# A change to a kernel

A Trainium2 kernel in raw Bass. Each change is traced through the code before it is run; then its result is given, and at the end why.

## The inputs

The reference program's inputs, by name, type and shape:

~~~text
x: float32 [32, 256, 256]
ctx_1024: float32 [32, 77, 256]
mask_1xSxS2_ff0: float32 [1, 256, 77]
g_xattn: float32 [2]
g_ffn: float32 [2]
L0_xattn_kernel_q: float32 [1, 1, 256, 256]
L0_xattn_kernel_k: float32 [1, 1, 256, 256]
L0_xattn_kernel_v: float32 [1, 1, 256, 256]
L0_xattn_bias_q: float32 [256]
L0_xattn_bias_k: float32 [256]
L0_xattn_bias_v: float32 [256]
L0_ffn_k0: bool [512, 1024]
L0_ffn_k1: bool [1024, 1024]
L0_ffn_k2: bool [1024, 256]
L0_ffn_s0: float32 []
L0_ffn_s1: float32 []
L0_ffn_s2: float32 []
L1_xattn_Wq: float32 [256, 256]
L1_xattn_Wkv: float32 [32, 256]
L1_xattn_Wc: float32 [256, 256]
L1_ffn_gate_w: float32 [256, 64]
L1_ffn_shared_gate_w: float32 [256, 1]
L1_ffn_shared_gate_up_w: float32 [256, 1024]
L1_ffn_shared_down_w: float32 [512, 256]
L1_ffn_expert_gate_up_w: float32 [64, 256, 256]
L1_ffn_expert_down_w: float32 [64, 128, 256]
~~~

## The kernel

This version passes the check below. Parts that the changes do not touch are left out, as marked.

~~~python
from contextlib import ExitStack
import numpy as np
import concourse.bass as bass
from concourse import mybir
F32 = mybir.dt.float32
F16 = mybir.dt.float16
BF16 = mybir.dt.bfloat16
I32 = mybir.dt.int32
U32 = mybir.dt.uint32
U8 = mybir.dt.uint8
ALU = mybir.AluOpType
ACT = mybir.ActivationFunctionType
AX = mybir.AxisListType.X
P = 128
NB, S, D = 32, 256, 256
S2 = 77
T2, C2 = S // P, D // P
F = 1024
FK = F // P
H, DH = 16, 16
HC = P // DH
HB = HC // 2
VW = DH + 1
E, IE, IS, CAP, TOPK = 64, 128, 512, 128, 8
SK = IS // P
NT = NB * S
XR = D + E
EPS = 1e-5
WS = 64.0
HS = 1.0 / 32
NEG = -1e30
XD = 4
GUESS = float(0x5F3759DF - (2 ** 23 + 2 ** 31) // 2)
def w(eng, sem, value):
    if isinstance(value, int) and value <= 0:
        return
    eng.wait_ge(sem, value)
class Many:
    def __init__(self, sem, per):
        self.sem, self.per = sem, per
    def nth(self, j, b):
        return b * self.per + j + 1
class Steps:
    def __init__(self, eng, sem, per):
        self.eng, self.sem, self.per = eng, sem, per
    def start(self, b):
        self.base, self.k = b * self.per, 0
# ... lines 48 to 51 left out
    def wait(self):
        self.eng.wait_ge(self.sem, self.base + self.k)
    def end(self):
        assert self.k == self.per, (self.k, self.per)
def build(nc, x, ctxT, maskT, g_xattn, g_ffn, wq0, wk0, wv0, bq0, bk0, bv0, k0, k1, k2, s0, s1, s2,
          wqT1, wkvT1, wcT1, gates_w, sgu_w, sdown_w, egu_w, edown_w, out, xrows, table):
    es = ExitStack()
    with es:
        def sb(name, shape, dt=F32):
            return es.enter_context(nc.sbuf_tensor(name, shape, dt))
        def sem(name):
            return es.enter_context(nc.semaphore(name))
        def sems(name, n):
            return [sem(f"{name}{i}") for i in range(n)]
        def many(name, per):
            return Many(sem(name), per)
        bank = [es.enter_context(nc.psum_tensor(f"bank{i}", [P, 512], F32)) for i in range(2)]
        ps_lg = es.enter_context(nc.psum_tensor("ps_lg", [P, 2, 512], F32))
        ps_pt0 = es.enter_context(nc.psum_tensor("ps_pt0", [P, 512], F32))
        ps_m = es.enter_context(nc.psum_tensor("ps_m", [P, 512], F32))
        ps_tr = es.enter_context(nc.psum_tensor("ps_tr", [P, 512], F32))
        ps_yo = es.enter_context(nc.psum_tensor("ps_yo", [P, 512], F32))
        ps_pt = [ps_pt0, ps_yo]
        ps_turned = [ps_tr, ps_tr, ps_pt0, ps_tr, ps_tr]
        ps_eg = [ps_tr, ps_m]
        def two(ap):
            return ap[:, :].rearrange("p (a n) -> p a n", a=2)
        ident = sb("ident", [P, P])
        ones16 = sb("ones16", [P, P], F16)
# ... lines 81 to 87 left out
        tokf = sb("tokf", [P, T2])
        toki = sb("toki", [P, T2], I32)
        sent = sb("sent", [E, CAP], I32)
        sc = sb("sc", [P, 16])
        G0X, F0, G1X, G1F = (sc[:, i:i + 1] for i in range(4))
        raw = sb("raw", [P, 7])
        tg = sb("tg", [P, 4])
# ... lines 95 to 102 left out
        VN = D + DH
# ... lines 104 to 184 left out
        x4 = sb("x4", [P, T2, D])
        slots_row = sb("slots_row", [E, CAP], I32)
        slots_f = sb("slots_f", [E, CAP])
        ids = sb("ids", [P, E], I32)
        gid = [sb(f"gid{i}", [P, 1], I32) for i in range(XD)]
        aid = [sb(f"aid{i}", [P, 1], I32) for i in range(XD)]
        xg = [sb(f"xg{i}", [P, XR]) for i in range(XD)]
        ew_h = [sb(f"ew{i}_h", [P, 3, D], F16) for i in range(XD)]
        ew_l = [sb(f"ew{i}_l", [P, 3, D], F16) for i in range(XD)]
        ew = [sb(f"ew{i}", [P, 3, D]) for i in range(2)]
        eg_h = [sb(f"eg{i}_h", [P, C2, P], F16) for i in range(2)]
        eg_l = [sb(f"eg{i}_l", [P, C2, P], F16) for i in range(2)]
        eth = [sb(f"eth{i}", [P, P]) for i in range(2)]
        ega = [sb(f"ega{i}", [P, P]) for i in range(2)]
        eac = [sb(f"eac{i}", [P, P]) for i in range(2)]
        ea_h = [sb(f"ea{i}_h", [P, P], F16) for i in range(2)]
        ea_l = [sb(f"ea{i}_l", [P, P], F16) for i in range(2)]
        ewt = [sb(f"ewt{i}", [P, 1]) for i in range(XD)]
        ey = [sb(f"ey{i}", [P, D]) for i in range(2)]
        consts = sem("consts")
        consts2 = sem("consts2")
        split_in, bools_in = sems("split_in", 10), sems("bools_in", 3)
# ... lines 207 to 212 left out
        table_dma = sem("table_dma")
# ... lines 214 to 237 left out
        cp_rdy, pos_ev, slots_ok, scattered, xr_out = (sem(n) for n in ("cp_rdy", "pos_ev", "slots_ok", "scattered", "xr_out"))
        gu_rdy, gu_th, gu_ac, gu_dve = many("gu_rdy", 4), many("gu_th", 4), many("gu_ac", 4), sem("gu_dve")
        ac_hi, ac_lo = many("ac_hi", 4), many("ac_lo", 4)
        dn_rdy, x4_ok, x4_out, tok_ok = sem("dn_rdy"), sem("x4_ok"), sem("x4_out"), sem("tok_ok")
        e_x, e_w = sems("e_x", XD), sems("e_w", 2)
        ids_in, ids_f, ids_t, ids_ok, e_gid, e_aid, e_out = (
            sem(n) for n in ("ids_in", "ids_f", "ids_t", "ids_ok", "e_gid", "e_aid", "e_out"))
        e_wh, e_wl, e_tr, e_trh, e_trl, e_gu, e_th, e_ga = (
            sem(n) for n in ("e_wh", "e_wl", "e_tr", "e_trh", "e_trl", "e_gu", "e_th", "e_ga"))
        e_ac, e_ach, e_acl, e_dn, e_wt, e_y = (sem(n) for n in ("e_ac", "e_ach", "e_acl", "e_dn", "e_wt", "e_y"))
        def each_expert(eng, step):
            for e in range(XD):
                step(e, e)
            with eng.Fori(1, E // XD - 1) as i:
                for u in range(XD):
                    step(i * XD + u, u)
            for e in range(E - XD, E):
                step(e, e % XD)
        def within(e, ahead):
            return not isinstance(e, int) or 0 <= e + ahead < E
        def fold(ap):
# ... lines 259 to 278 left out
        FOR_A, FOR_C, FOR_D = range(0, 5), range(5, 8), range(8, 10)
# ... lines 280 to 284 left out
        def _(sp):
            def load_split(k):
                src, dst = splits[k][:2]
                sp.dma_start(dst, src).then_inc(split_in[k], 16)
# ... lines 289 to 298 left out
            def store_rows(b):
                sp.wait_ge(ch_ok, b + 1)
                sp.wait_ge(ln_nm[3], b + 1)
                sp.dma_start(xrows[bass.ds(b * S, S)].rearrange("(t p) n -> p t n", p=P), xr[:, :, :]).then_inc(xr_out, 16)
            def store_x4(b):
                sp.wait_ge(x4_ok, b + 1)
                sp.dma_start(out[bass.ds(b * S, S)].rearrange("(t p) n -> p t n", p=P), x4[:, :, :]).then_inc(x4_out, 16)
# ... lines 306 to 318 left out
            for k in FOR_C:
                load_split(k)
            sp.wait_ge(consts, 1)
            sp.dma_start(table.rearrange("(e c) o -> e (c o)", c=CAP), sent[:, :]).then_inc(table_dma, 16)
            sp.wait_ge(consts2, 25)
            sp.dma_start(out[NT:NT + CAP], xg[0][:, 0:D]).then_inc(table_dma, 16)
            sp.wait_ge(bools_ok, 1)
            load_split(9)
            sp.wait_ge(bools_ok, 2)
            load_split(8)
            load_x(1)
# ... lines 330 to 343 left out
            for b in range(NB - 4, NB):
                store_x4(b)
                store_rows(b)
            sp.wait_ge(scattered, 16 * T2 * TOPK * NB)
            sp.dma_start(slots_row[:, :], table.rearrange("(e c) o -> e (c o)", c=CAP)).then_inc(ids_in, 16)
            def load_weights(e, u):
                w(sp, e_wl, e - 1)
                sp.dma_start(ew[u % 2][:, 0:2, :], egu_w[bass.ds(e, 1)].rearrange("o (c p) n -> p (o c) n", p=P)).then_inc(e_w[u % 2], 16)
                sp.dma_start(ew[u % 2][:, 2, :], edown_w[bass.ds(e, 1)].rearrange("o p n -> p (o n)")).then_inc(e_w[u % 2], 16)
            each_expert(sp, load_weights)
            sp.wait_ge(e_out, 16 * E)
        @block.gpsimd
        def _(pool):
            g = nc.gpsimd
            g.iota(sent[:, :], pattern=[[1, CAP]], base=NT, channel_multiplier=0).then_inc(consts, 1)
            g.memset(ident[:, :], 0.0).then_inc(consts2, 1)
            g.memset(before16[:, :], 1.0).then_inc(consts2, 1)
            g.memset(row0[:, :], 1.0).then_inc(consts2, 1)
            g.memset(headmask[:, :], 1.0).then_inc(consts2, 1)
# ... lines 363 to 374 left out
            g.iota(iota_k[:, :], pattern=[[1, S2]], base=0, channel_multiplier=0,
                   allow_small_or_imprecise_dtypes=True).then_inc(consts2, 1)
            g.iota(ebase[:, :], pattern=[[-CAP, E]], base=NT, channel_multiplier=0,
                   allow_small_or_imprecise_dtypes=True).then_inc(consts2, 1)
            g.iota(tokf[:, :], pattern=[[P, T2]], base=-S, channel_multiplier=1,
                   allow_small_or_imprecise_dtypes=True).then_inc(consts2, 1)
            g.memset(ones16[:, :], 1.0).then_inc(consts2, 1)
            g.memset(pad_in[:, :], 0.0).then_inc(consts2, 1)
            g.memset(threehalf[:, :], 1.5).then_inc(consts2, 1)
            g.memset(carry[:, :], 0.0).then_inc(consts2, 1)
            g.memset(ctx_h[:, :, :], 0.0).then_inc(consts2, 1)
            g.memset(ctx_l[:, :, :], 0.0).then_inc(consts2, 1)
            for rows in xg:
                g.memset(rows[:, :], 0.0).then_inc(consts2, 1)
            g.memset(vc_h[:, :], 0.0).then_inc(consts2, 1)
            g.memset(vc_l[:, :], 0.0).then_inc(consts2, 1)
            g.memset(pool_pad[:, :], 0.0).then_inc(consts2, 1)
            pool.wait_ge(consts2, 25)
            def plain(site):
                return g.tensor_tensor(pool_pad[:, site:site + 1], pad_in[:, :], pad_in[:, :], ALU.mult)
            def split_ctx(b):
# ... lines 396 to 433 left out
            def keep_x1(b):
                pool.wait_ge(x1_ok, b + 1)
                w(pool, x2_ok, b)
                if not isinstance(b, int):
                    plain(2)
                g.tensor_copy(x1_kept[:, :, :], x1[:, :, :]).then_inc(x1_copied, 1)
# ... lines 440 to 464 left out
            def rows(n, last=False):
                take_ctx(n)
                if not last:
                    split_ctx(n + 1)
                    ln_norm(n + 1)
                take_keys(n)
# ... lines 471 to 475 left out
            rows(1)
            keep_x1(2)
            rows(2)
            pool.wait_ge(table_dma, 32)
            scatter(0)
            keep_x1(3)
            with pool.Fori(3, NB - 1) as n:
# ... lines 483 to 490 left out
            def gather(e, u):
                pool.wait_ge(e_gid, e + 1)
                w(pool, e_tr, e - XD + 1)
                w(pool, e_wt, e - XD + 1)
                if not isinstance(e, int):
                    plain(3).then_inc(pad_ok, 1)
                g.indirect_dma_start(
                    out=xg[u][:, :], out_offset=None, in_=xrows,
                    in_offset=bass.IndirectOffsetOnAxis(ap=gid[u][:, 0:1], axis=0),
                    bounds_check=NT - 1, oob_is_err=False).then_inc(e_x[u], 16)
            def add_out(e, u):
                pool.wait_ge(e_y, e + 1)
                pool.wait_ge(e_aid, e + 1)
                w(pool, e_out, 16 * e)
                if not isinstance(e, int):
                    plain(4).then_inc(pad_ok, 1)
                g.indirect_dma_start(
                    out=out, out_offset=bass.IndirectOffsetOnAxis(ap=aid[u][:, 0:1], axis=0),
                    in_=ey[u % 2][:, :], in_offset=None, bounds_check=NT + CAP - 1, oob_is_err=True,
                    compute_op=ALU.add).then_inc(e_out, 16)
            g.memset(pool_pad[:, 3:5], 0.0).then_inc(pad_ok, 2)
            for e in range(XD - 1):
                gather(e, e)
            def step(e, u):
                if not isinstance(e, int):
                    pool.wait_ge(pad_ok, 2 * (e - XD + 1))
                if within(e, XD - 1):
                    gather(e + XD - 1, (u - 1) % XD)
                if within(e, -1):
                    add_out(e - 1, (u - 1) % XD)
# ... lines 521 to 523 left out
        def _(act):
            a = nc.scalar
            def split_high(ks):
                for k in ks:
# ... lines 528 to 533 left out
                    else:
                        a.activation(hi, landed, ACT.Copy, scale=WS).then_inc(setup_hi, 1)
            split_high(FOR_A)
            act.wait_ge(small_dma, 16 * 9)
            a.activation(tg[:, :], raw[:, 0:4], ACT.Tanh).then_inc(gates_tanh, 1)
            act.wait_ge(consts2, 25)
            def ln_norm(i, b, src, dst):
                act.wait_ge(ln_cf[i], b + 1)
                for t in range(T2):
                    ins = a.activation(dst[:, t, 0:D], src[:, t, :], ACT.Identity, bias=nb[i][:, t:t + 1], scale=rs[i][:, t:t + 1])
                ins.then_inc(ln_nm[i], 1)
# ... lines 545 to 601 left out
            def d_gu(j, b):
                act.wait_ge(gu_rdy.sem, gu_rdy.nth(j, b))
                w(act, gu_ac.sem, gu_ac.nth(j, b - 1))
                a.activation(th[:, j, :], bank[j % 2][:, 0:S], ACT.Tanh, scale=0.5 / WS).then_inc(gu_th.sem, 1)
# ... lines 606 to 609 left out
            def first(n, c, m, d):
                if n is not None:
                    w(act, l1_rdy.sem, l1_rdy.nth(3, n - 1))
                    b_l0(0, n)
                    b_l0(1, n)
                if c is not None:
                    tr_high(2, c, xt_h[2])
                if n is not None:
                    b_l0(2, n)
                    b_l0(3, n)
                if c is not None:
                    c_qp(c)
                if n is not None:
                    b_l1(0, n)
                if c is not None:
                    c_exp(0, c)
                if n is not None:
                    b_l1(1, n)
                for r in range(4):
                    if c is not None:
                        c_pt(2 * r, c)
                        c_pt(2 * r + 1, c)
                        if r < 3:
                            c_exp(r + 1, c)
                    if n is not None and r == 1:
                        b_l1(2, n)
                    if m is not None and r == 1:
                        tr_high(0, m, xt_h[0])
                if n is not None:
                    b_l1(3, n)
            def second(n, c, m, d):
                if m is not None:
                    a_q(m)
                if c is not None:
                    tr_high(4, c, at_h)
                if m is not None:
                    a_kv(m)
                    a_vals(m)
                    a_s(m)
                    a_sv(m)
                if c is not None:
                    w(act, xr_out, 16 * c)
                    ln_norm(3, c, x3, xr)
                    tr_high(3, c, xt_h[3])
                    d_gu(0, c)
                if m is not None:
                    ln_norm(1, m, x1, xn[1])
                if c is not None:
                    d_gu(1, c)
                if m is not None:
                    tr_high(1, m, xt_h[1])
                if c is not None:
                    d_ac(0, c)
                    d_ac(1, c)
                    d_gu(2, c)
                    d_route(c)
                    d_gu(3, c)
                    d_ac(2, c)
                    d_ac(3, c)
                if n is not None:
                    ln_norm(2, n, x2, xn[2])
# ... lines 671 to 685 left out
            first(None, NB - 1, None, NB - 2)
            second(None, NB - 1, None, NB - 2)
            first(None, None, None, NB - 1)
            def split_weights(e, u):
                act.wait_ge(e_w[u % 2], (e - u % 2) * 16 + 32)
                w(act, e_dn, e - XD + 1)
                a.activation(ew_h[u][:, :, :], ew[u % 2][:, :, :], ACT.Copy, scale=WS).then_inc(e_wh, 1)
            def rows_high(e, u):
                act.wait_ge(e_tr, e + 1)
                w(act, e_gu, e - 1)
                a.activation(eg_h[u % 2][:, :, :], ps_eg[u % 2][:, 0:D].rearrange("p (c n) -> p c n", c=C2), ACT.Copy).then_inc(e_trh, 1)
            def expert(e, u):
                if within(e, 1):
                    rows_high(e + 1, (u + 1) % XD)
                act.wait_ge(e_gu, e + 1)
                w(act, e_ga, e - 1)
                a.activation(eth[u % 2][:, :], bank[u % 2][:, 0:P], ACT.Tanh, scale=0.5 / WS).then_inc(e_th, 1)
                act.wait_ge(e_ac, e + 1)
                w(act, e_dn, e - 1)
                a.activation(ea_h[u % 2][:, :], eac[u % 2][:, :], ACT.Copy).then_inc(e_ach, 1)
                if within(e, 2):
                    split_weights(e + 2, (u + 2) % XD)
            split_weights(0, 0)
            split_weights(1, 1)
            rows_high(0, 0)
            each_expert(act, expert)
        @block.tensor
        def _(pe):
            mm = nc.tensor.matmul
            def three(out_, parts, start=True, stop=True):
                seq = [(sh, mh) for sh, sl, mh, ml in parts] + [(sh, ml) for sh, sl, mh, ml in parts] \
                    + [(sl, mh) for sh, sl, mh, ml in parts]
                for i, (s_, m_) in enumerate(seq):
                    ins = mm(out_, s_, m_, start=(start and i == 0), stop=(stop and i == len(seq) - 1))
                return ins
# ... lines 721 to 865 left out
            def d_gu(j, b):
                if j < 2:
                    w(pe, l1_lo.sem, l1_lo.nth(2 + j, b + 1 if not isinstance(b, int) else min(b + 1, NB - 1)))
                else:
                    pe.wait_ge(gu_ac.sem, gu_ac.nth(j - 2, b))
                for i in range(2):
                    m = i * SK + j
                    ins = three(two(bank[j % 2])[:, i, :],
                                [(gu_h[:, c, m * P:(m + 1) * P], gu_l[:, c, m * P:(m + 1) * P], xt_h[3][:, c, :], xt_l[3][:, c, :]) for c in range(C2)])
                ins.then_inc(gu_rdy.sem, 1)
# ... lines 876 to 951 left out
            def second(n, c, m, d):
                if m is not None:
                    if c is not None:
                        pe.wait_ge(z_ok.sem, z_ok.nth(3, c))
                        pe.wait_ge(pt_lo_ok.sem, pt_lo_ok.nth(6, c))
                    a_q(m)
                if c is not None:
                    if d is not None:
                        pe.wait_ge(pos_ev, d + 1)
                    c_att(c)
                if m is not None:
                    a_kv(m)
                    a_vals(m)
                if c is not None:
                    c_wc(c)
                if m is not None:
                    a_s(m)
                if n is not None:
                    b_l2(0, n)
                if m is not None:
                    a_sv(m)
                if n is not None:
                    b_l2(1, n)
                if c is not None:
                    pe.wait_ge(tr_lo[4], c + 1)
                    transposes(3, c, xr)
                    if m is not None:
                        pe.wait_ge(vp_ev, m + 1)
                    d_route(c)
                    d_gu(0, c)
                    d_gu(1, c)
                if m is not None:
                    if c is not None:
                        pe.wait_ge(tr_lo[3], c + 1)
                    else:
                        pe.wait_ge(tr_lo[0], m + 1)
                    transposes(1, m, xn[1])
                if c is not None:
                    d_gu(2, c)
                    d_gu(3, c)
            pe.wait_ge(consts2, 25)
            pe.wait_ge(setup_lo, 5)
            first(None, None, 0, None)
            second(None, None, 0, None)
# ... lines 996 to 1013 left out
            pe.wait_ge(tr_lo[3], NB)
            pe.wait_ge(pos_ev, NB)
            pe.wait_ge(gu_ac.sem, gu_ac.nth(3, NB - 1))
            pe.wait_ge(ids_f, 1)
            nc.tensor.transpose(ps_yo[:, 0:E], slots_f[:, :], ident[0:E, 0:E]).then_inc(ids_t, 1)
            def rows_turned(e, u):
                pe.wait_ge(e_x[u], (e - u) * (16 // XD) + 16)
                w(pe, e_trl, e - 1)
                for c in range(C2):
                    ins = nc.tensor.transpose(ps_eg[u % 2][:, c * P:(c + 1) * P], xg[u][:, c * P:(c + 1) * P], ident[:, :])
                ins.then_inc(e_tr, 1)
            def down(e, u):
                pe.wait_ge(e_acl, e + 1)
                w(pe, e_y, e - 1)
                three(ps_lg[:, u % 2, 0:D], [(ea_h[u % 2][:, :], ea_l[u % 2][:, :], ew_h[u][:, 2, :], ew_l[u][:, 2, :])]).then_inc(e_dn, 1)
            def expert(e, u):
                if within(e, 1):
                    rows_turned(e + 1, (u + 1) % XD)
                pe.wait_ge(e_trl, e + 1)
                pe.wait_ge(e_wl, e + 1)
                w(pe, e_ac, e - 1)
                for g_ in range(2):
                    cc = slice(g_ * IE, (g_ + 1) * IE)
                    ins = three(bank[u % 2][:, g_ * P:(g_ + 1) * P],
                                [(ew_h[u][:, c, cc], ew_l[u][:, c, cc], eg_h[u % 2][:, c, :], eg_l[u % 2][:, c, :]) for c in range(C2)])
                ins.then_inc(e_gu, 1)
                if within(e, -1):
                    down(e - 1, (u - 1) % XD)
            rows_turned(0, 0)
            each_expert(pe, expert)
            down(E - 1, (E - 1) % XD)
        @block.vector
        def _(dve):
            v = nc.vector
            ln_chain = [Steps(dve, ln_dve[i], 10 if i else 3) for i in range(4)]
            def plain(site):
                v.memset(dve_pad[:, site:site + 1], 0.0)
# ... lines 1051 to 1064 left out
            def do(ins):
                setup.did(ins)
            def fold_gates():
# ... lines 1068 to 1082 left out
                do(v.tensor_scalar(G1X, tg[:, 1:2], 1 / WS, None, ALU.mult))
                do(v.tensor_scalar(G1F, tg[:, 3:4], 0.5 / WS, None, ALU.mult))
                do(v.tensor_scalar(sc[:, 6:7], sg[:, 1:2], 2.0 * HS, None, ALU.mult))
                do(v.tensor_scalar(sc[:, 7:8], tg[:, 3:4], 1 / WS, None, ALU.mult))
                setup.wait()
            def from_bools(k):
                dve.wait_ge(bools_in[k], 16)
                if k == 0:
                    do(v.tensor_tensor(wb0[:, :, :], byte_rows(0)[:, 0:C2, :], byte_rows(0)[:, C2:4, :], ALU.subtract))
                    setup.wait()
                    ins = v.tensor_scalar(wb0[:, :, :], wb0[:, :, :], sg[:, 0:1], None, ALU.mult)
                    setup.end()
                elif k == 1:
                    ins = v.tensor_scalar(wb1[:, :, :], byte_rows(1), 0.5, sc[:, 6:7], ALU.subtract, ALU.mult)
                else:
                    ins = v.tensor_scalar(wb2[:, :, :], byte_rows(2), 2.0, 1.0, ALU.mult, ALU.subtract)
                ins.then_inc(bools_ok, 1)
# ... lines 1100 to 1143 left out
            def tr_low(i, b, lo, hi):
                dve.wait_ge(tr_hi[i], b + 1)
                v.tensor_tensor(lo[:, :, :], two(ps_turned[i]), hi[:, :, :], ALU.subtract).then_inc(tr_lo[i], 1)
# ... lines 1147 to 1288 left out
            def d_gu(j, b):
                dve.wait_ge(gu_th.sem, gu_th.nth(j, b))
                two_ = two(bank[j % 2])
                v.scalar_tensor_tensor(ga[:, j, :], th[:, j, :], 1.0, two_[:, 0, :], ALU.add, ALU.mult).then_inc(gu_dve, 1)
                dve.wait_ge(gu_dve, 4 * b + j + 1)
                v.scalar_tensor_tensor(ac[:, j, :], ga[:, j, :], 0.5 / (WS * WS), two_[:, 1, :], ALU.mult, ALU.mult).then_inc(gu_ac.sem, 1)
# ... lines 1295 to 1305 left out
            def first(n, c, m, d):
                if n is not None:
                    b_l0(0, n)
                    b_l0(1, n)
                if c is not None:
                    tr_low(2, c, xt_l[2], xt_h[2])
                if n is not None:
                    b_l0(2, n)
                    b_l0(3, n)
                if c is not None:
                    c_qp(c)
                if c is not None:
                    c_argmax(c)
                if d is not None:
                    d_x4(d)
                if c is not None:
                    c_counts(c)
                if d is not None:
                    d_choose(d)
                if n is not None:
                    b_l1(0, n)
                if c is not None:
                    c_max(0, c)
                if m is not None:
                    ln_first(m)
                if n is not None:
                    b_l1(1, n)
                for r in range(4):
                    if m is not None and r == 2:
                        tr_low(0, m, xt_l[0], xt_h[0])
                    if c is not None:
                        if r < 3:
                            c_max(r + 1, c)
                        c_pt(2 * r, c)
                        c_pt(2 * r + 1, c)
                    if n is not None and r == 1:
                        b_l1(2, n)
                    if c is not None:
                        c_norm(r, c)
                    if d is not None and r == 2:
                        d_pos(d)
                if n is not None:
                    b_l1(3, n)
                if d is not None:
                    d_slots(d)
            def second(n, c, m, d):
                if c is not None:
                    tr_low(4, c, at_l, at_h)
                if m is not None:
                    a_v(m)
                if c is not None:
                    c_x3(c)
                    ln_sums(3, c, x3, x3_ok)
                    ln_guess(3)
                if m is not None:
                    a_l(m)
                if c is not None:
                    ln_coef(3)
                def beside_second_norm():
                    parts = []
                    if c is not None:
                        parts.append(lambda: tr_low(3, c, xt_l[3], xt_h[3]))
                    if n is not None:
                        parts.append(lambda: b_x2(n))
                        parts.append(lambda: ln_sums(2, n, x2, x2_ok))
                    return parts
                if m is not None:
                    a_x1(m)
                    ln_sums(1, m, x1, x1_ok)
                    ln_guess(1)
                    ln_coef(1, beside_second_norm())
                else:
                    for part in beside_second_norm():
                        part()
                if c is not None:
                    d_gu(0, c)
                if n is not None:
                    ln_guess(2)
                if c is not None:
                    d_gu(1, c)
                if m is not None:
                    tr_low(1, m, xt_l[1], xt_h[1])
                if c is not None:
                    d_max(c)
                    d_ac(0, c)
                beside = [] if c is None else [lambda: d_gu(2, c), lambda: d_ac(1, c), lambda: d_gu(3, c)]
                if n is not None:
                    ln_coef(2, beside)
                else:
                    for part in beside:
                        part()
                if c is not None:
                    d_ac(2, c)
                    d_ac(3, c)
            ln_first(0)
            split_low(FOR_A)
            fold_gates()
            from_bools(0)
            from_bools(1)
            dve.wait_ge(consts2, 25)
            tr_low(0, 0, xt_l[0], xt_h[0])
            second(None, None, 0, None)
            from_bools(2)
# ... lines 1409 to 1421 left out
            first(None, NB - 1, None, NB - 2)
            second(None, NB - 1, None, NB - 2)
            first(None, None, None, NB - 1)
            dve.wait_ge(ids_in, 16)
            v.tensor_copy(slots_f[:, :], slots_row[:, :]).then_inc(ids_f, 1)
            dve.wait_ge(ids_t, 1)
            v.tensor_copy(ids[:, :], ps_yo[:, 0:E]).then_inc(ids_ok, 1)
            dve.wait_ge(ids_ok, 1)
            def gather_ids(e, u):
                w(dve, e_tr, e - XD + 1)
                v.tensor_copy(gid[u][:, :], ids[:, bass.ds(e, 1)]).then_inc(e_gid, 1)
            def split_weights(e, u):
                dve.wait_ge(e_wh, e + 1)
                v.scalar_tensor_tensor(ew_l[u][:, :, :], ew[u % 2][:, :, :], WS, ew_h[u][:, :, :], ALU.mult, ALU.subtract).then_inc(e_wl, 1)
            def rows_low(e, u):
                dve.wait_ge(e_trh, e + 1)
                v.tensor_scalar(ewt[u][:, :], xg[u][:, bass.ds(D + e, 1)], sc[:, 7:8], None, ALU.mult).then_inc(e_wt, 1)
                v.tensor_tensor(eg_l[u % 2][:, :, :], ps_eg[u % 2][:, 0:D].rearrange("p (c n) -> p c n", c=C2), eg_h[u % 2][:, :, :],
                                ALU.subtract).then_inc(e_trl, 1)
            def weighted(e, u):
                dve.wait_ge(e_wt, e + 1)
                dve.wait_ge(e_dn, e + 1)
                w(dve, e_out, 16 * (e - 1))
                v.tensor_copy(aid[u][:, :], ids[:, bass.ds(e, 1)]).then_inc(e_aid, 1)
                v.tensor_scalar(ey[u % 2][:, :], ps_lg[:, u % 2, 0:D], ewt[u][:, 0:1], None, ALU.mult).then_inc(e_y, 1)
            def expert(e, u):
                if within(e, XD - 1):
                    gather_ids(e + XD - 1, (u - 1) % XD)
                if within(e, 1):
                    rows_low(e + 1, (u + 1) % XD)
                dve.wait_ge(e_th, e + 1)
                v.scalar_tensor_tensor(ega[u % 2][:, :], eth[u % 2][:, :], 1.0, bank[u % 2][:, 0:P], ALU.add, ALU.mult).then_inc(e_ga, 1)
                dve.wait_ge(e_ga, e + 1)
                v.scalar_tensor_tensor(eac[u % 2][:, :], ega[u % 2][:, :], 0.5 / (WS * WS), bank[u % 2][:, P:2 * P], ALU.mult, ALU.mult).then_inc(e_ac, 1)
                if within(e, -1):
                    weighted(e - 1, (u - 1) % XD)
                dve.wait_ge(e_ach, e + 1)
                v.tensor_tensor(ea_l[u % 2][:, :], eac[u % 2][:, :], ea_h[u % 2][:, :], ALU.subtract).then_inc(e_acl, 1)
                if within(e, 2):
                    split_weights(e + 2, (u + 2) % XD)
            for e in range(XD - 1):
                gather_ids(e, e)
            split_weights(0, 0)
            split_weights(1, 1)
            rows_low(0, 0)
            each_expert(dve, expert)
            weighted(E - 1, (E - 1) % XD)
def kernel(**inputs):
    from concourse import bacc as _bacc
    from concourse.bass_utils import run_bass_kernel_spmd as _run
# ... lines 1472 to 1488 left out
    for name, v in f.items():
        v = np.ascontiguousarray(v)
        arrays[f"in_{name}"] = v
        args.append(nc.dram_tensor(f"in_{name}", v.shape, mybir.dt.from_np(v.dtype), kind="ExternalInput").ap())
    out = nc.dram_tensor("out_0", [NT + CAP, D], F32, kind="ExternalOutput").ap()
    xrows = nc.dram_tensor("xrows", [NT, XR], F32, kind="Internal").ap()
    table = nc.dram_tensor("table", [E * CAP, 1], I32, kind="Internal").ap()
    build(nc, *args, out, xrows, table)
# ... lines 1497 to 1499 left out
~~~

## The check

Each version is built for the chip and then run in the instruction-level simulator with its race detector on. The run must end, and the outputs must be finite and agree with the reference within bounds. A version can fail by a data race, a semaphore race, a deadlock, NaN or inf, wrong values, a read of memory that it has not written, or a refusal by the build. The simulator fills memory that was never written with NaN and refuses most reads of bytes that still belong to an earlier tile. The race detector takes semaphore waits and drains, with what follows from them, as order. Queue order serves between TensorE's matmuls and transposes, except in the row-tile case below; on another engine it does not order a compute instruction's write after an earlier compute instruction's read, whatever the distance. It also counts as data races, when nothing orders them, two engines on one PSUM bank and 32-partition quadrant, reads included; two matmuls from different row tiles of one tiling mode into one bank and quadrant; and two Pool instructions in which different Q7 cores both read or both write the same 16 partitions, the cores being counted from each operand's start partition. A wait on an engine's compute instruction covers its earlier compute instructions. Most reads of SBUF or PSUM bytes last written under another tensor's name are refused, padding included.

## Change 1, to the kernel above

~~~diff
--- before.py
+++ after.py
@@ -74,6 +74,7 @@
         ps_pt = [ps_pt0, ps_yo]
         ps_turned = [ps_tr, ps_tr, ps_pt0, ps_tr, ps_tr]
         ps_eg = [ps_tr, ps_m]
+        ps_row = [ps_pt0, ps_yo]
         def two(ap):
             return ap[:, :].rearrange("p (a n) -> p a n", a=2)
         ident = sb("ident", [P, P])
@@ -88,6 +89,7 @@
         tokf = sb("tokf", [P, T2])
         toki = sb("toki", [P, T2], I32)
         sent = sb("sent", [E, CAP], I32)
+        spare = sb("spare", [P, 2])
         sc = sb("sc", [P, 16])
         G0X, F0, G1X, G1F = (sc[:, i:i + 1] for i in range(4))
         raw = sb("raw", [P, 7])
@@ -185,22 +187,22 @@
         x4 = sb("x4", [P, T2, D])
         slots_row = sb("slots_row", [E, CAP], I32)
         slots_f = sb("slots_f", [E, CAP])
-        ids = sb("ids", [P, E], I32)
+        slots_h, slots_l = sb("slots_h", [P, CAP], F16), sb("slots_l", [P, CAP], F16)
+        ident16 = sb("ident16", [P, P], F16)
+        ids, idsf = sb("ids", [P, E], I32), sb("idsf", [P, E])
         gid = [sb(f"gid{i}", [P, 1], I32) for i in range(XD)]
         aid = [sb(f"aid{i}", [P, 1], I32) for i in range(XD)]
         xg = [sb(f"xg{i}", [P, XR]) for i in range(XD)]
-        ew_h = [sb(f"ew{i}_h", [P, 3, D], F16) for i in range(XD)]
-        ew_l = [sb(f"ew{i}_l", [P, 3, D], F16) for i in range(XD)]
-        ew = [sb(f"ew{i}", [P, 3, D]) for i in range(2)]
-        eg_h = [sb(f"eg{i}_h", [P, C2, P], F16) for i in range(2)]
-        eg_l = [sb(f"eg{i}_l", [P, C2, P], F16) for i in range(2)]
+        ew = [sb(f"ew{i}", [P, 3, D]) for i in range(XD)]
+        eg = [sb(f"eg{i}", [P, C2, P]) for i in range(2)]
         eth = [sb(f"eth{i}", [P, P]) for i in range(2)]
         ega = [sb(f"ega{i}", [P, P]) for i in range(2)]
         eac = [sb(f"eac{i}", [P, P]) for i in range(2)]
-        ea_h = [sb(f"ea{i}_h", [P, P], F16) for i in range(2)]
-        ea_l = [sb(f"ea{i}_l", [P, P], F16) for i in range(2)]
         ewt = [sb(f"ewt{i}", [P, 1]) for i in range(XD)]
-        ey = [sb(f"ey{i}", [P, D]) for i in range(2)]
+        ey0 = [sb(f"ey0{i}", [P, D]) for i in range(2)]
+        ey = [sb(f"ey{i}", [P, D]) for i in range(XD)]
+        same = [sb(f"same{i}", [P, P]) for i in range(2)]
+        moved = [sb(f"moved{i}", [P, 1]) for i in range(2)]
         consts = sem("consts")
         consts2 = sem("consts2")
         split_in, bools_in = sems("split_in", 10), sems("bools_in", 3)
@@ -239,14 +241,16 @@
         gu_rdy, gu_th, gu_ac, gu_dve = many("gu_rdy", 4), many("gu_th", 4), many("gu_ac", 4), sem("gu_dve")
         ac_hi, ac_lo = many("ac_hi", 4), many("ac_lo", 4)
         dn_rdy, x4_ok, x4_out, tok_ok = sem("dn_rdy"), sem("x4_ok"), sem("x4_out"), sem("tok_ok")
-        e_x, e_w = sems("e_x", XD), sems("e_w", 2)
-        ids_in, ids_f, ids_t, ids_ok, e_gid, e_aid, e_out = (
-            sem(n) for n in ("ids_in", "ids_f", "ids_t", "ids_ok", "e_gid", "e_aid", "e_out"))
-        e_wh, e_wl, e_tr, e_trh, e_trl, e_gu, e_th, e_ga = (
-            sem(n) for n in ("e_wh", "e_wl", "e_tr", "e_trh", "e_trl", "e_gu", "e_th", "e_ga"))
-        e_ac, e_ach, e_acl, e_dn, e_wt, e_y = (sem(n) for n in ("e_ac", "e_ach", "e_acl", "e_dn", "e_wt", "e_y"))
-        def each_expert(eng, step):
-            for e in range(XD):
+        e_x, e_w, e_out = sems("e_x", XD), sems("e_w", XD), sems("e_out", 2)
+        ids_in, ids_f, ids_t, ids_ok, e_gid, e_aid = (
+            sem(n) for n in ("ids_in", "ids_f", "ids_t", "ids_ok", "e_gid", "e_aid"))
+        e_tr, e_eg, e_gu, e_th, e_ga, e_ac, e_dn, e_wt, e_y0 = (
+            sem(n) for n in ("e_tr", "e_eg", "e_gu", "e_th", "e_ga", "e_ac", "e_dn", "e_wt", "e_y0"))
+        e_row, e_same, e_moved, e_cr, e_y = (sem(n) for n in ("e_row", "e_same", "e_moved", "e_cr", "e_y"))
+        def outs(e, u):
+            return 8 * (e - u % 2) + 16
+        def each_expert(eng, step, start=0):
+            for e in range(start, XD):
                 step(e, e)
             with eng.Fori(1, E // XD - 1) as i:
                 for u in range(XD):
@@ -320,8 +324,9 @@
                 load_split(k)
             sp.wait_ge(consts, 1)
             sp.dma_start(table.rearrange("(e c) o -> e (c o)", c=CAP), sent[:, :]).then_inc(table_dma, 16)
-            sp.wait_ge(consts2, 25)
-            sp.dma_start(out[NT:NT + CAP], xg[0][:, 0:D]).then_inc(table_dma, 16)
+            sp.wait_ge(consts2, 26)
+            for k in range(3):
+                sp.dma_start(out[NT + k * CAP:NT + (k + 1) * CAP], xg[0][:, 0:D]).then_inc(table_dma, 16)
             sp.wait_ge(bools_ok, 1)
             load_split(9)
             sp.wait_ge(bools_ok, 2)
@@ -344,14 +349,19 @@
             for b in range(NB - 4, NB):
                 store_x4(b)
                 store_rows(b)
-            sp.wait_ge(scattered, 16 * T2 * TOPK * NB)
-            sp.dma_start(slots_row[:, :], table.rearrange("(e c) o -> e (c o)", c=CAP)).then_inc(ids_in, 16)
             def load_weights(e, u):
-                w(sp, e_wl, e - 1)
-                sp.dma_start(ew[u % 2][:, 0:2, :], egu_w[bass.ds(e, 1)].rearrange("o (c p) n -> p (o c) n", p=P)).then_inc(e_w[u % 2], 16)
-                sp.dma_start(ew[u % 2][:, 2, :], edown_w[bass.ds(e, 1)].rearrange("o p n -> p (o n)")).then_inc(e_w[u % 2], 16)
-            each_expert(sp, load_weights)
-            sp.wait_ge(e_out, 16 * E)
+                w(sp, e_dn, e - XD + 1)
+                sp.dma_start(ew[u][:, 0:2, :], egu_w[bass.ds(e, 1)].rearrange("o (c p) n -> p (o c) n", p=P)).then_inc(e_w[u], 16)
+                sp.dma_start(ew[u][:, 2, :], edown_w[bass.ds(e, 1)].rearrange("o p n -> p (o n)")).then_inc(e_w[u], 16)
+            def load_slots():
+                sp.wait_ge(scattered, 16 * T2 * TOPK * NB)
+                sp.dma_start(slots_row[:, :], table.rearrange("(e c) o -> e (c o)", c=CAP)).then_inc(ids_in, 16)
+            for e in range(XD):
+                load_weights(e, e)
+            load_slots()
+            each_expert(sp, load_weights, XD)
+            for par in range(2):
+                sp.wait_ge(e_out[par], outs(E - 2 + par, par))
         @block.gpsimd
         def _(pool):
             g = nc.gpsimd
@@ -378,6 +388,8 @@
                    allow_small_or_imprecise_dtypes=True).then_inc(consts2, 1)
             g.iota(tokf[:, :], pattern=[[P, T2]], base=-S, channel_multiplier=1,
                    allow_small_or_imprecise_dtypes=True).then_inc(consts2, 1)
+            g.iota(spare[:, :], pattern=[[CAP, 2]], base=NT + CAP, channel_multiplier=1,
+                   allow_small_or_imprecise_dtypes=True).then_inc(consts2, 1)
             g.memset(ones16[:, :], 1.0).then_inc(consts2, 1)
             g.memset(pad_in[:, :], 0.0).then_inc(consts2, 1)
             g.memset(threehalf[:, :], 1.5).then_inc(consts2, 1)
@@ -389,7 +401,7 @@
             g.memset(vc_h[:, :], 0.0).then_inc(consts2, 1)
             g.memset(vc_l[:, :], 0.0).then_inc(consts2, 1)
             g.memset(pool_pad[:, :], 0.0).then_inc(consts2, 1)
-            pool.wait_ge(consts2, 25)
+            pool.wait_ge(consts2, 26)
             def plain(site):
                 return g.tensor_tensor(pool_pad[:, site:site + 1], pad_in[:, :], pad_in[:, :], ALU.mult)
             def split_ctx(b):
@@ -476,7 +488,7 @@
             rows(1)
             keep_x1(2)
             rows(2)
-            pool.wait_ge(table_dma, 32)
+            pool.wait_ge(table_dma, 64)
             scatter(0)
             keep_x1(3)
             with pool.Fori(3, NB - 1) as n:
@@ -501,13 +513,14 @@
             def add_out(e, u):
                 pool.wait_ge(e_y, e + 1)
                 pool.wait_ge(e_aid, e + 1)
-                w(pool, e_out, 16 * e)
+                if within(e, -2):
+                    pool.wait_ge(e_out[u % 2], outs(e, u) - 16)
                 if not isinstance(e, int):
                     plain(4).then_inc(pad_ok, 1)
                 g.indirect_dma_start(
                     out=out, out_offset=bass.IndirectOffsetOnAxis(ap=aid[u][:, 0:1], axis=0),
-                    in_=ey[u % 2][:, :], in_offset=None, bounds_check=NT + CAP - 1, oob_is_err=True,
-                    compute_op=ALU.add).then_inc(e_out, 16)
+                    in_=ey[u][:, :], in_offset=None, bounds_check=NT + 3 * CAP - 1, oob_is_err=True,
+                    compute_op=ALU.add).then_inc(e_out[u % 2], 16)
             g.memset(pool_pad[:, 3:5], 0.0).then_inc(pad_ok, 2)
             for e in range(XD - 1):
                 gather(e, e)
@@ -536,7 +549,7 @@
             split_high(FOR_A)
             act.wait_ge(small_dma, 16 * 9)
             a.activation(tg[:, :], raw[:, 0:4], ACT.Tanh).then_inc(gates_tanh, 1)
-            act.wait_ge(consts2, 25)
+            act.wait_ge(consts2, 26)
             def ln_norm(i, b, src, dst):
                 act.wait_ge(ln_cf[i], b + 1)
                 for t in range(T2):
@@ -686,29 +699,26 @@
             first(None, NB - 1, None, NB - 2)
             second(None, NB - 1, None, NB - 2)
             first(None, None, None, NB - 1)
-            def split_weights(e, u):
-                act.wait_ge(e_w[u % 2], (e - u % 2) * 16 + 32)
-                w(act, e_dn, e - XD + 1)
-                a.activation(ew_h[u][:, :, :], ew[u % 2][:, :, :], ACT.Copy, scale=WS).then_inc(e_wh, 1)
-            def rows_high(e, u):
+            def rows_copy(e, u):
                 act.wait_ge(e_tr, e + 1)
                 w(act, e_gu, e - 1)
-                a.activation(eg_h[u % 2][:, :, :], ps_eg[u % 2][:, 0:D].rearrange("p (c n) -> p c n", c=C2), ACT.Copy).then_inc(e_trh, 1)
+                a.activation(eg[u % 2][:, :, :], ps_eg[u % 2][:, 0:D].rearrange("p (c n) -> p c n", c=C2), ACT.Copy).then_inc(e_eg, 1)
+            def weighted(e, u):
+                act.wait_ge(e_dn, e + 1)
+                act.wait_ge(e_wt, e + 1)
+                w(act, e_y, e - 1)
+                a.activation(ey0[u % 2][:, :], ps_lg[:, u % 2, 0:D], ACT.Copy, scale=ewt[u][:, 0:1]).then_inc(e_y0, 1)
             def expert(e, u):
                 if within(e, 1):
-                    rows_high(e + 1, (u + 1) % XD)
+                    rows_copy(e + 1, (u + 1) % XD)
                 act.wait_ge(e_gu, e + 1)
                 w(act, e_ga, e - 1)
-                a.activation(eth[u % 2][:, :], bank[u % 2][:, 0:P], ACT.Tanh, scale=0.5 / WS).then_inc(e_th, 1)
-                act.wait_ge(e_ac, e + 1)
-                w(act, e_dn, e - 1)
-                a.activation(ea_h[u % 2][:, :], eac[u % 2][:, :], ACT.Copy).then_inc(e_ach, 1)
-                if within(e, 2):
-                    split_weights(e + 2, (u + 2) % XD)
-            split_weights(0, 0)
-            split_weights(1, 1)
-            rows_high(0, 0)
+                a.activation(eth[u % 2][:, :], bank[u % 2][:, 0:P], ACT.Tanh, scale=0.5).then_inc(e_th, 1)
+                if within(e, -1):
+                    weighted(e - 1, (u - 1) % XD)
+            rows_copy(0, 0)
             each_expert(act, expert)
+            weighted(E - 1, (E - 1) % XD)
         @block.tensor
         def _(pe):
             mm = nc.tensor.matmul
@@ -989,7 +999,7 @@
                 if c is not None:
                     d_gu(2, c)
                     d_gu(3, c)
-            pe.wait_ge(consts2, 25)
+            pe.wait_ge(consts2, 26)
             pe.wait_ge(setup_lo, 5)
             first(None, None, 0, None)
             second(None, None, 0, None)
@@ -1014,34 +1024,52 @@
             pe.wait_ge(tr_lo[3], NB)
             pe.wait_ge(pos_ev, NB)
             pe.wait_ge(gu_ac.sem, gu_ac.nth(3, NB - 1))
-            pe.wait_ge(ids_f, 1)
+            pe.wait_ge(ids_f, 2)
             nc.tensor.transpose(ps_yo[:, 0:E], slots_f[:, :], ident[0:E, 0:E]).then_inc(ids_t, 1)
             def rows_turned(e, u):
                 pe.wait_ge(e_x[u], (e - u) * (16 // XD) + 16)
-                w(pe, e_trl, e - 1)
+                w(pe, e_eg, e - 1)
+                w(pe, e_same, e - 2)
                 for c in range(C2):
                     ins = nc.tensor.transpose(ps_eg[u % 2][:, c * P:(c + 1) * P], xg[u][:, c * P:(c + 1) * P], ident[:, :])
                 ins.then_inc(e_tr, 1)
+            def ids_across(e, u):
+                for half in (slots_h, slots_l):
+                    ins = mm(ps_row[u % 2][:, 0:CAP], ident16[:, bass.ds(e, 1)].to_broadcast([P, P]), half[:, :],
+                             start=(half is slots_h), stop=(half is slots_l))
+                ins.then_inc(e_row, 1)
+            def gate_up(e, u):
+                pe.wait_ge(e_eg, e + 1)
+                pe.wait_ge(e_w[u], (e - u) * (32 // XD) + 32)
+                w(pe, e_ac, e - 1)
+                for g_ in range(2):
+                    for c in range(C2):
+                        ins = mm(bank[u % 2][:, g_ * P:(g_ + 1) * P], ew[u][:, c, g_ * IE:(g_ + 1) * IE], eg[u % 2][:, c, :],
+                                 start=(c == 0), stop=(c == C2 - 1))
+                ins.then_inc(e_gu, 1)
             def down(e, u):
-                pe.wait_ge(e_acl, e + 1)
-                w(pe, e_y, e - 1)
-                three(ps_lg[:, u % 2, 0:D], [(ea_h[u % 2][:, :], ea_l[u % 2][:, :], ew_h[u][:, 2, :], ew_l[u][:, 2, :])]).then_inc(e_dn, 1)
+                pe.wait_ge(e_ac, e + 1)
+                w(pe, e_y0, e - 1)
+                mm(ps_lg[:, u % 2, 0:D], eac[u % 2][:, :], ew[u][:, 2, :], start=True, stop=True).then_inc(e_dn, 1)
+            def carried(e, u):
+                pe.wait_ge(e_same, e)
+                pe.wait_ge(e_y, e)
+                mm(ps_lg[:, u % 2, D:2 * D], same[u % 2][:, :], ey[(u - 1) % XD][:, :], start=True, stop=True).then_inc(e_cr, 1)
             def expert(e, u):
                 if within(e, 1):
                     rows_turned(e + 1, (u + 1) % XD)
-                pe.wait_ge(e_trl, e + 1)
-                pe.wait_ge(e_wl, e + 1)
-                w(pe, e_ac, e - 1)
-                for g_ in range(2):
-                    cc = slice(g_ * IE, (g_ + 1) * IE)
-                    ins = three(bank[u % 2][:, g_ * P:(g_ + 1) * P],
-                                [(ew_h[u][:, c, cc], ew_l[u][:, c, cc], eg_h[u % 2][:, c, :], eg_l[u % 2][:, c, :]) for c in range(C2)])
-                ins.then_inc(e_gu, 1)
+                    ids_across(e + 1, (u + 1) % XD)
+                gate_up(e, u)
                 if within(e, -1):
                     down(e - 1, (u - 1) % XD)
+                if within(e, -2):
+                    carried(e - 1, (u - 1) % XD)
             rows_turned(0, 0)
+            pe.wait_ge(ids_f, 4)
+            pe.wait_ge(ids_ok, 1)
             each_expert(pe, expert)
             down(E - 1, (E - 1) % XD)
+            carried(E - 1, (E - 1) % XD)
         @block.vector
         def _(dve):
             v = nc.vector
@@ -1083,7 +1111,7 @@
                 do(v.tensor_scalar(G1X, tg[:, 1:2], 1 / WS, None, ALU.mult))
                 do(v.tensor_scalar(G1F, tg[:, 3:4], 0.5 / WS, None, ALU.mult))
                 do(v.tensor_scalar(sc[:, 6:7], sg[:, 1:2], 2.0 * HS, None, ALU.mult))
-                do(v.tensor_scalar(sc[:, 7:8], tg[:, 3:4], 1 / WS, None, ALU.mult))
+                do(v.tensor_copy(sc[:, 7:8], tg[:, 3:4]))
                 setup.wait()
             def from_bools(k):
                 dve.wait_ge(bools_in[k], 16)
@@ -1402,7 +1430,7 @@
             fold_gates()
             from_bools(0)
             from_bools(1)
-            dve.wait_ge(consts2, 25)
+            dve.wait_ge(consts2, 26)
             tr_low(0, 0, xt_l[0], xt_h[0])
             second(None, None, 0, None)
             from_bools(2)
@@ -1422,50 +1450,67 @@
             first(None, NB - 1, None, NB - 2)
             second(None, NB - 1, None, NB - 2)
             first(None, None, None, NB - 1)
+            v.tensor_copy(ident16[:, :], ident[:, :])
+            v.memset(slots_h[:, :], 0.0)
+            v.memset(slots_l[:, :], 0.0).then_inc(ids_f, 1)
             dve.wait_ge(ids_in, 16)
             v.tensor_copy(slots_f[:, :], slots_row[:, :]).then_inc(ids_f, 1)
+            dve.wait_ge(ids_f, 1)
+            v.tensor_copy(slots_h[0:E, :], slots_row[:, :]).then_inc(ids_f, 1)
+            dve.wait_ge(ids_f, 3)
+            v.tensor_tensor(slots_l[0:E, :], slots_f[:, :], slots_h[0:E, :], ALU.subtract).then_inc(ids_f, 1)
             dve.wait_ge(ids_t, 1)
-            v.tensor_copy(ids[:, :], ps_yo[:, 0:E]).then_inc(ids_ok, 1)
+            v.tensor_copy(ids[:, :], ps_yo[:, 0:E])
+            v.tensor_copy(idsf[:, :], ps_yo[:, 0:E]).then_inc(ids_ok, 1)
             dve.wait_ge(ids_ok, 1)
             def gather_ids(e, u):
                 w(dve, e_tr, e - XD + 1)
                 v.tensor_copy(gid[u][:, :], ids[:, bass.ds(e, 1)]).then_inc(e_gid, 1)
-            def split_weights(e, u):
-                dve.wait_ge(e_wh, e + 1)
-                v.scalar_tensor_tensor(ew_l[u][:, :, :], ew[u % 2][:, :, :], WS, ew_h[u][:, :, :], ALU.mult, ALU.subtract).then_inc(e_wl, 1)
-            def rows_low(e, u):
-                dve.wait_ge(e_trh, e + 1)
+            def match(e, u):
+                dve.wait_ge(e_row, e)
+                w(dve, e_cr, e - 2)
+                v.tensor_scalar(same[u % 2][:, :], ps_row[u % 2][:, 0:CAP], idsf[:, bass.ds(e - 1, 1)], None, ALU.is_equal).then_inc(e_same, 1)
+            def weight(e, u):
+                dve.wait_ge(e_tr, e + 1)
                 v.tensor_scalar(ewt[u][:, :], xg[u][:, bass.ds(D + e, 1)], sc[:, 7:8], None, ALU.mult).then_inc(e_wt, 1)
-                v.tensor_tensor(eg_l[u % 2][:, :, :], ps_eg[u % 2][:, 0:D].rearrange("p (c n) -> p c n", c=C2), eg_h[u % 2][:, :, :],
-                                ALU.subtract).then_inc(e_trl, 1)
-            def weighted(e, u):
-                dve.wait_ge(e_wt, e + 1)
-                dve.wait_ge(e_dn, e + 1)
-                w(dve, e_out, 16 * (e - 1))
-                v.tensor_copy(aid[u][:, :], ids[:, bass.ds(e, 1)]).then_inc(e_aid, 1)
-                v.tensor_scalar(ey[u % 2][:, :], ps_lg[:, u % 2, 0:D], ewt[u][:, 0:1], None, ALU.mult).then_inc(e_y, 1)
+            def targets(e, u):
+                dve.wait_ge(e_same, e + 1)
+                v.tensor_reduce(moved[u % 2][:, :], same[(u + 1) % 2][:, :], AX, ALU.max).then_inc(e_moved, 1)
+                if within(e, -XD):
+                    dve.wait_ge(e_out[u % 2], outs(e, u) - 32)
+                dve.wait_ge(e_moved, e + 1)
+                v.tensor_scalar(aid[u][:, :], moved[u % 2][:, :], spare[:, u % 2:u % 2 + 1], idsf[:, bass.ds(e, 1)], ALU.mult, ALU.max).then_inc(e_aid, 1)
+            def summed(e, u):
+                dve.wait_ge(e_y0, e + 1)
+                if within(e, -XD):
+                    dve.wait_ge(e_out[u % 2], outs(e, u) - 32)
+                if within(e, -1):
+                    dve.wait_ge(e_cr, e)
+                    v.tensor_tensor(ey[u][:, :], ey0[u % 2][:, :], ps_lg[:, u % 2, D:2 * D], ALU.add).then_inc(e_y, 1)
+                else:
+                    v.tensor_copy(ey[u][:, :], ey0[u % 2][:, :]).then_inc(e_y, 1)
             def expert(e, u):
+                if within(e, -1):
+                    match(e, u)
                 if within(e, XD - 1):
                     gather_ids(e + XD - 1, (u - 1) % XD)
                 if within(e, 1):
-                    rows_low(e + 1, (u + 1) % XD)
+                    weight(e + 1, (u + 1) % XD)
+                if within(e, -1):
+                    targets(e - 1, (u - 1) % XD)
                 dve.wait_ge(e_th, e + 1)
                 v.scalar_tensor_tensor(ega[u % 2][:, :], eth[u % 2][:, :], 1.0, bank[u % 2][:, 0:P], ALU.add, ALU.mult).then_inc(e_ga, 1)
                 dve.wait_ge(e_ga, e + 1)
-                v.scalar_tensor_tensor(eac[u % 2][:, :], ega[u % 2][:, :], 0.5 / (WS * WS), bank[u % 2][:, P:2 * P], ALU.mult, ALU.mult).then_inc(e_ac, 1)
+                v.scalar_tensor_tensor(eac[u % 2][:, :], ega[u % 2][:, :], 0.5, bank[u % 2][:, P:2 * P], ALU.mult, ALU.mult).then_inc(e_ac, 1)
                 if within(e, -1):
-                    weighted(e - 1, (u - 1) % XD)
-                dve.wait_ge(e_ach, e + 1)
-                v.tensor_tensor(ea_l[u % 2][:, :], eac[u % 2][:, :], ea_h[u % 2][:, :], ALU.subtract).then_inc(e_acl, 1)
-                if within(e, 2):
-                    split_weights(e + 2, (u + 2) % XD)
+                    summed(e - 1, (u - 1) % XD)
             for e in range(XD - 1):
                 gather_ids(e, e)
-            split_weights(0, 0)
-            split_weights(1, 1)
-            rows_low(0, 0)
+            weight(0, 0)
             each_expert(dve, expert)
-            weighted(E - 1, (E - 1) % XD)
+            summed(E - 1, (E - 1) % XD)
+            dve.wait_ge(e_out[1], outs(E - 1, 3) - 32)
+            v.tensor_copy(aid[(E - 1) % XD][:, :], ids[:, E - 1:E]).then_inc(e_aid, 1)
 def kernel(**inputs):
     from concourse import bacc as _bacc
     from concourse.bass_utils import run_bass_kernel_spmd as _run
@@ -1490,7 +1535,7 @@
         v = np.ascontiguousarray(v)
         arrays[f"in_{name}"] = v
         args.append(nc.dram_tensor(f"in_{name}", v.shape, mybir.dt.from_np(v.dtype), kind="ExternalInput").ap())
-    out = nc.dram_tensor("out_0", [NT + CAP, D], F32, kind="ExternalOutput").ap()
+    out = nc.dram_tensor("out_0", [NT + 3 * CAP, D], F32, kind="ExternalOutput").ap()
     xrows = nc.dram_tensor("xrows", [NT, XR], F32, kind="Internal").ap()
     table = nc.dram_tensor("table", [E * CAP, 1], I32, kind="Internal").ap()
     build(nc, *args, out, xrows, table)
~~~

### Trace

1. The diff, in order.
 - `ps_row = [ps_pt0, ps_yo]` aliases two banks; `spare` is new, [P,2].
 - Buffers: `slots_h/l`, `ident16`, `idsf`, four `ew` in fp32, `eg`, `ey0` (2), `ey` (4), `same` (2) and `moved` (2) come in. The `_h/_l` expert halves go.
 - Semaphores: `e_w` is 4 and `e_out` is 2. `e_eg, e_y0, e_row, e_same, e_moved, e_cr` are new. `outs` and `start` are added.
 - SP: consts2 is 26, three spare blocks of `out` are zeroed, weights load ahead, and the slots load comes later.
 - Pool: iota of `spare`, `table_dma` 64, and `add_out` by parity with `ey[u]`.
 - ACT: `rows_copy` and `weighted`, with the splits removed.
 - PE: `ids_across`, fp32 `gate_up`, `down`, `carried`.
 - DVE: slot halves, `match`, `weight`, `targets`, `summed`, a last `aid` copy, and `sc[:,7:8]` unscaled.
 - `out` has NT+384 rows.

2. Counts. One Pool instruction with `consts2` is added, so 25 becomes 26, and every printed wait reads 26. `table_dma` gets one store of `sent` and three of zeros, 4×16 = 64, which the Pool wait matches. `e_w[u]` gets 32 per expert: e=0 waits 32, e=4 waits 4×8+32 = 64, e=63 (u=3) waits 60×8+32 = 512 = 16×32. `outs`: e=0 gives 16, e=2 gives 32, e=63 gives 8×62+16 = 512, the 32 experts of its parity.

3. Space. Removed: eight fp16 weight halves of 1536 B and some small tiles. Added: two `ew` of 3072 B, two `ey0` and two more `ey` of 1024 B, and several of 512 B or less. Growth is not an issue.

4. Slot preparation on DVE. `ident16`, then memsets of `slots_h` and `slots_l`, with `ids_f` 1 on the last. `slots_f` gives 2; `slots_h[0:E]` follows a wait of 1 and gives 3; `slots_l[0:E]` follows a wait of 3 and gives 4. Is every byte read by `ids_across` written? Partitions 64..127 come from the memsets and 0..63 from the copies, and PE waits `ids_f` 4. That wait covers the `ident16` copy too. The transposition waits 2, after `slots_f`. `ids` and `idsf` come from `ps_yo`, and PE waits `ids_ok` 1 before it rewrites `ps_yo` for e=1. Closed.

5. `ps_row` reuse. `ids_across(1)` writes `ps_yo` and `ids_across(2)` writes `ps_pt0`. `match(e)` raises `e_same` to e, the first being e=1. Before `ids_across(e)`, `rows_turned(e)` waits `e_same` ≥ e-2, which is the last reader of that bank. For e=3 that is `match(1)`. Earlier uses of `ps_pt0` belong to the row phase; `pos_ev`, `tr_lo[3]` and `gu_ac` waits stand before, and the lines that end its use are partly left out.

6. `same`. `match(e)` overwrites `same[e%2]`, last read by `carried(e-2)` and `targets(e-3)`. The wait `e_cr` ≥ e-2 covers the first, since `carried` starts at 1 and raises `e_cr` to its own e. `targets(e-3)` waited for its own `e_moved`, so the second is finished. `targets(62)` runs in expert 63 and reads `same[1]` from `match(63)`. Closed.

7. `aid`, `ey`. `targets(e)` and `summed(e)` for e≥4 wait `outs(e,u)-32`, the count after e-4. For e=4: 48-32 = 16, the scatter of e=0. `e_aid` gets 63 from `targets` and one from the last copy, 64 in all, and the last `add_out` needs 64. `add_out` waits `outs-16`, so one scatter per parity is in flight. Two scatters in flight at once have opposite parity: rows repeated between neighbours are sent to `spare` rows by `targets`, with the sum carried forward. NT+128.. and NT+256.. differ by parity, and the bound NT+383 matches `out`.

8. Can the waits close a cycle? PE expert(e) needs `e_y` ≥ e-1 for `carried(e-1)`, that is, `summed(e-2)` at the end of DVE expert(e-1), which needs `gate_up(e-1)` and `carried(e-2)` of PE expert(e-1). `match(e)` needs `ids_across(e)`, issued in PE expert(e-1), and `carried(e-2)`, in the same expert. Each of these two chains goes back to an earlier expert of PE, and SP loads four experts before the slots. No cycle appears.

9. `ewt[u]`: `weight(e)` overwrites what `weighted(e-4)` read. DVE has by then run `summed(e-3)` with `e_y0` ≥ e-2, which covers it.

10. The PSUM bank of `down` and `carried`. `ps_lg` is [P, 2, 512] fp32, so each middle index is 2048 B, one bank. `down(e)` writes `ps_lg[:, u % 2, 0:D]` and `carried(e)` writes `ps_lg[:, u % 2, D:2 * D]`: the same bank, all four quadrants. `weighted(e)` on ACT reads `ps_lg[:, u % 2, 0:D]`, and `summed(e)` on DVE reads the upper half. Is each pair of engines ordered?
 - `down(e)` against `weighted(e-2)`: `e_y0` ≥ e-1, ordered.
 - `down(e)` against `summed(e-2)`: `e_ac` ≥ e+1 is raised in DVE expert(e), after that sum, so ordered.
 - `summed(e)` against `weighted(e)` and `carried(e)`: waits `e_y0` ≥ e+1 and `e_cr` ≥ e, ordered.
 - `carried(e)` against `weighted(e)`: see next.

11. Take e=1. PE in expert(2) issues `down(1)`, whose completion makes `e_dn` 2, then `carried(1)` after `e_same` ≥ 1 and `e_y` ≥ 1. `e_y` 1 comes from `summed(0)`, behind `weighted(0)`, not `weighted(1)`. On ACT, `weighted(1)` waits `e_dn` ≥ 2, `e_wt` ≥ 2 and, through `w`, `e_y` ≥ 0, which is dropped. It then reads bank 1, columns 0..255, while PE may write bank 1, columns 256..511. Does an indirect edge exist? `carried(1)` waits for nothing that ACT raises after `weighted(1)`, because `e_y0` 2 is waited on only by `summed(1)` and `down(2)` or later. `weighted(1)` waits for no `e_cr`. Neither direction is ordered, and the columns being disjoint does not help: the Trainium skill on PSUM says two engines on one bank and quadrant collide even at a different address, reads included. At e=30, `carried(30)` waits `e_y` ≥ 30, and `weighted(30)` waits `e_dn` ≥ 31 and `e_y` ≥ 29: the same gap. At e=63 the tail `down`, `carried` repeats it.

12. Remaining places. The two `gate_up` groups in one bank run one after the other, so a later `start` clears only bits of a finished group. Scales: weights lose WS and `sc[:,7:8]` loses 1/WS, consistent with the 0.5 factors. Operand engines are legal: no Pool access to PSUM.

13. Ranking: counts, buffers and progress hold. The one fault is step 11, an unordered TensorE write and ScalarE read in one `ps_lg` bank, present from expert 1 on every schedule as a missing order. The forecast is a data race reported as a PSUM bank conflict.

Verdict before the run: it fails with a data race (chance of passing: 4 in 100).

### Result

The version failed with a data race.

~~~text
PsumBankConflict: PSUM bank conflict (core 0): Activation READ(ps_lg) and the earlier PE WRITE(ps_lg) both use PSUM bank 3, partitions 0-31, and nothing orders them: the earlier instruction is PE instruction #17342 and engine Activation is only synchronized with PE instructions through #17341.
Prior Instruction I-5110 :  PE Matmult wait:S[e_y]>=1 out=[dt.float32@ps_lg_set+768:[[1024, 128], [1, 256]]] in=[dt.float32@ey0_set:[[256, 128], [1, 256]], dt.float32@same1_set:[[128, 128], [1, 128]]] start_tensor_calc=True stop_tensor_calc=True tile_size=(128, 128) tile_position=(0, 0)  update:S[e_cr]++1
Current Instruction I-1774 : ACT Activation wait:S[e_wt]>=2 out=[dt.float32@ey01_set:[[256, 128], [1, 256]]] in=[dt.float32@ps_lg_set+512:[[1024, 128], [1, 256]], 0, dt.float32@ewt1_set:[[1, 128], [1, 1]], 0] func=ActivationFunctionType.Copy  update:S[e_y0]++1
~~~

## Trying a fix

Step 11 found it: PE #17342 is `carried(1)`, waiting `e_y` ≥ 1 and writing `ps_lg` at +768; Activation is `weighted(1)`, reading at +512 in bank 3, ordered only through #17341. `carried(e)` must wait for `e_y0` ≥ e+1, `weighted(e)`.

~~~diff
--- before.py
+++ after.py
@@ -1053,4 +1053,5 @@
                 mm(ps_lg[:, u % 2, 0:D], eac[u % 2][:, :], ew[u][:, 2, :], start=True, stop=True).then_inc(e_dn, 1)
             def carried(e, u):
+                pe.wait_ge(e_y0, e + 1)
                 pe.wait_ge(e_same, e)
                 pe.wait_ge(e_y, e)
~~~

Each `carried(e)` now starts after `weighted(e)` has read the bank, in the loop and in the tail alike. `weighted(e)` needs `down(e)`, `gate_up(e + 1)` and `rows_turned(e + 2)`, all issued before that `carried(e)`, and older DVE work, so no cycle closes; at e=63 the count 64 is reached. No space is added. The remaining risk is a fault this one hid, chiefly in the two scatters of opposite parity. Chance of passing: 84 in 100.

The patched version passed the check.

The pass confirms that `carried(e)` now follows `weighted(e)` in the bank they share and that the added wait closes no cycle; the patched version was not run on a chip. The patch cures the fault. It gives up the overlap of `carried(e)` with `weighted(e)` and keeps the rest of the change.

## Why change 1 failed

The rule is in the check and in the Trainium skill's PSUM page: two engines on one bank and 32-partition quadrant collide even at disjoint columns, reads included.

Before the change, expert output had one matmul group per bank. `down` waited for `e_y`, and its one reader, `weighted` on DVE, waited for `e_dn`, so both directions were ordered.

On a chip the two can overlap in time; the PSUM page says that raises `PSUM_COLLISION` and mostly returns wrong data to the reader (not run here).

The trace in hindsight. Step 11 decided it, with the message's pair and expert; the trace's "bank 1" is index 1 of `ps_lg`, the message's bank 3. Step 10 had rightly cleared the other `ps_lg` pairs it lists.

One detail of step 11 is false: "waited on only by `summed(1)` and `down(2)` or later". `down(e)` has `w(pe, e_y0, e - 1)`, so `down(2)` waits for 1 and the first `down` to wait for 2 is `down(3)`. The missing order stands.

The counts of steps 2 and 7 recount correctly. Step 3's list of added tiles omits the two `eg` of 1024 B; the four removed `eg` halves of 512 B are as large together, so its conclusion stands. Step 5 leaned on partly left-out lines for the earlier uses of `ps_pt0`. The failing run stopped too early to settle step 8's claim of no cycle, but the patched version has the same waits and one more, and it ran to the end.

To carry over. When a new matmul result is put in the unused columns of a PSUM bank, check every other engine's access to that bank and quadrant, not only those to the new columns. A reader's wait for the earlier matmul does not by itself order it against a second one issued behind it.
